# A change to a kernel

A Trainium2 kernel in raw Bass. Each change is traced through the code before it is run; then its result is given, and at the end why.

## The inputs

From the reference program:

~~~python
kernel_name = 'mk_gps_d2_gnn_r8_4cd7da'
~~~

The reference program's inputs, by name, type and shape:

~~~text
x: float32 [1024, 512]
src: int32 [33792]
dst: int32 [33792]
edge_attr_64: float32 [33792, 64]
L0_gnn_Wq: float32 [512, 512]
L0_gnn_bq: float32 [512]
L0_gnn_Wk: float32 [512, 512]
L0_gnn_bk: float32 [512]
L0_gnn_Wv: float32 [512, 512]
L0_gnn_bv: float32 [512]
L0_mix_w_qkv: float32 [512, 1536]
L0_mix_w_out: float32 [512, 512]
L0_mix_b_out: float32 [512]
L0_ffn_switch_w: float32 [16, 512]
L0_ffn_switch_b: float32 [16]
L0_ffn_expert_w: float32 [16, 512, 512]
L0_ffn_expert_b: float32 [16, 512]
L1_gnn_u: float32 [1, 16]
L1_gnn_W1: float32 [576, 1024]
L1_gnn_b1: float32 [1024]
L1_gnn_W2: float32 [1024, 512]
L1_gnn_b2: float32 [512]
L1_mix_base_centers: float32 [8, 16, 64]
L1_mix_center_deltas: float32 [8, 16, 64]
L1_mix_log_scales: float32 [8, 16]
L1_mix_log_amps: float32 [8, 16]
L1_mix_movement_scale_param: float32 [1]
L1_mix_temperature: float32 [1]
L1_mix_qkv_w: float32 [1536, 512]
L1_mix_out_w: float32 [512, 512]
L1_ffn_router_w: float32 [64, 512]
L1_ffn_w1: float32 [256, 512]
L1_ffn_b1: float32 [256]
L1_ffn_w2: float32 [512, 256]
L1_ffn_b2: float32 [512]
~~~

## The kernel

This version passes the check below. Parts that the changes do not touch are left out, as marked.

~~~python
from contextlib import ExitStack
import numpy as np
import concourse.bass as bass
from concourse import mybir
F32 = mybir.dt.float32
F32R = mybir.dt.float32r
I32 = mybir.dt.int32
BF16 = mybir.dt.bfloat16
U32 = mybir.dt.uint32
U16 = mybir.dt.uint16
I16 = mybir.dt.int16
ALU = mybir.AluOpType
ACT = mybir.ActivationFunctionType
AX = mybir.AxisListType.X
P = 128
N = 1024
D = 512
T = N // P
C = D // P
HALF = N // 2
TH = T // 2
# ... lines 22 to 46 left out
HEADS = 8
PAIRS = HEADS // 2
HD = D // HEADS
SPLATS = 16
KROWS = 3 * SPLATS
MROWS = KROWS + 2
# ... lines 53 to 57 left out
K_ID, K_TRI, K_IOTA, K_ONE = 0, 128, 256, 384
# ... lines 59 to 82 left out
def plan_jobs():
    jobs = []
    turn = [0]
    def add(*name, bank=None):
        if bank is None:
            bank = turn[0] % 8
# ... lines 89 to 106 left out
    for i, (name, _) in enumerate(middle_steps()):
# ... lines 108 to 120 left out
    for th in range(2):
# ... lines 122 to 138 left out
        for th in range(2):
# ... lines 140 to 147 left out
    for step in splat_steps():
# ... lines 149 to 158 left out
    for step in attention_steps():
        if step[0] in ("mT", "oU", "oT"):
# ... lines 161 to 169 left out
    for th in range(2):
# ... lines 171 to 175 left out
        for th in range(2):
# ... lines 177 to 187 left out
def splat_steps():
    steps = []
# ... lines 190 to 204 left out
    return steps
def vector_order():
    order, held = [], []
    for step in splat_steps():
        if step[0] == "d2":
            held.append([step, 2])
            continue
        if step[0] in ("p", "V1", "mT"):
# ... lines 213 to 215 left out
            order.append(step)
            continue
        order.append(step)
# ... lines 219 to 223 left out
    return order
def attention_steps():
    steps = []
    lag = 3
# ... lines 228 to 233 stand in the diff
            steps.append(("mT", PAIRS - 1))
# ... lines 235 to 245 stand in the diff
           ("W1a", 0, ("AV", 7)), ("W2a", 1, ("AV", 7)), ("W1b", 0, ("H", 0, 1, 3)),
           ("W2b", 1, ("HW", 0, 1, 3)), ("Lq", 0, ("H", 1, 1, 3)), ("Lk", 1, ("HW", 1, 1, 3)),
           ("Lv", 0, ("p", "q", 3, 1)), ("Lo", 1, ("p", "k", 3, 1)), ("F", 0, ("O", 7, 1))]
ROW_LOADS = [(0, 2), (2, 8), (8, 16)]
GROUPS = [((0, 2), (2, 4), (4, 6), (6, 8)), ((0, 4), (4, 7), (7, 8)), ((0, 2), (2, 4), (4, 8)), ((0, 4), (4, 7), (7, 8))]
def build(nc, a):
    jobs = plan_jobs()
    index = {name: i for i, (name, _) in enumerate(jobs)}
    assert len(index) == len(jobs)
    bank_of = dict(jobs)
    turn_of, seen = {}, [0] * 8
    for name, b in jobs:
        turn_of[name] = seen[b]
        seen[b] += 1
# ... lines 260 to 266 stand in the diff
                             default=None) for name in windex}
    with ExitStack() as ctx:
        def sb(name, shape, dt=F32):
            return ctx.enter_context(nc.sbuf_tensor(name, shape, dt))
        def f32(ap):
            return ap[:].bitcast(F32)
        def sem(name):
            return ctx.enter_context(nc.semaphore(name))
# ... lines 275 to 288 stand in the diff
        bank = ctx.enter_context(nc.psum_tensor("bank", [P, 8, 512], F32))
        iota = kst[:, K_IOTA:K_IOTA + P]
        ident = kst[:, K_ID:K_ID + P]
        tri = kst[:, K_TRI:K_TRI + P]
        ones = kst[:, K_ONE:K_ONE + P]
        edges = arena[:, 0:EDGE_RING * EK * EA].rearrange("p (c k d) -> p c k d", k=EK, d=EA)
        AW = T * D
        xres = arena[:, 0:AW].rearrange("p (t d) -> p t d", t=T)
        scores = arena[:, AW:3 * AW].rearrange("p (t j) -> p t j", t=T)
        nadj = arena[:, 3 * AW:3 * AW + T * NW // 2].bitcast(U16).rearrange("p (t j) -> p t j", t=T)
        counter = arena[:, 4 * AW + P:4 * AW + P + CELLS * EK // 2].bitcast(I16).rearrange("p (r k) -> p r k", k=EK)
        ering = arena[:, AW:AW + WRING * C * D].rearrange("p (w c d) -> p w c d", w=WRING, c=C)
        gath = arena[:, AW:2 * AW].rearrange("p (t d) -> p t d", t=T)
        aggT = arena[0:EA + 1, 2 * AW:2 * AW + N]
        w1e = arena[0:EA + 1, 2 * AW + N:2 * AW + 2 * N]
        pring = arena[:, 3 * AW:4 * AW].rearrange("p (r i) -> p r i", r=4)
        VW = T * HEADS * (HD + 1)
        vone = nc.alloc_sbuf_tensor_at("vone", [P, 2, T, HEADS, HD + 1], F32R, offset=arena_at + 4 * AW)
        pexp = arena[:, AW + 2 * VW:AW + 2 * VW + 3 * 2 * HALF].rearrange("p (r b i) -> p r b i", r=3, b=2)
        otmp = arena[0:HD + 1, AW + 2 * VW + 6 * HALF:AW + 2 * VW + 8 * HALF].rearrange("p (b i) -> p b i", b=2)
        def psplit(r, v):
            if r < 2:
                return slot[0][:, v, 2 * r:2 * r + 2, :]
            return xT[1][:, v, C - 2:C, :]
        tail = arena[:, 4 * AW:4 * AW + 6 * P].rearrange("p (r t e) -> p r t e", r=6, t=T)
        big6 = arena[:, AW:AW + 8 * D].rearrange("p (r t e) -> p r t e", r=8, t=T)
        csquare = gath[:, 0, :]
        flat = xn[:, :, :].rearrange("p t d -> p (t d)")
        at_ = [0]
        def part(words):
            at_[0] += words
            return flat[:, at_[0] - words:at_[0]]
# ... lines 321 to 326 left out
        src16 = part(IDS // 2).bitcast(I16).rearrange("p (c k) -> p c k", k=EK)
        itmp = [flat[:, i * IDS:(i + 1) * IDS].bitcast(I32) for i in range(2)]
        meta = agg[:, :, :].rearrange("p t e -> p (t e)")
# ... lines 330 to 336 stand in the diff
        ey = [wraw[0:CAPR, r, 2 * D:3 * D] for r in range(2)]
        xbT = [wraw[:, r, 3 * D:3 * D + C * CAPR].rearrange("p (c s) -> p c s", c=C) for r in range(2)]
        srci = wraw[:, 1, 0:IDS].bitcast(I32)
        dsti = wraw[:, 1, IDS:2 * IDS].bitcast(I32)
        dstr = wraw[0:NCH, 1, 2 * IDS:2 * IDS + CHUNK].bitcast(I32)
        ends = wraw[0:NCH, 1, 2 * IDS + CHUNK:2 * IDS + CHUNK + SPANS]
# ... lines 343 to 349 stand in the diff
            "p (v c s) -> p v c s", v=3, c=PAIRS)
        stat = cols[:, 0:48].rearrange("p (t s) -> p t s", t=T)
        mv = cols[:, 48:64].rearrange("p (t s) -> p t s", t=T)
        rstd = cols[:, 64:72]
        c_a, c_b, c_c, c_d, c_e, c_f, c_g, c_h = (cols[:, 72 + 8 * i:80 + 8 * i] for i in range(8))
# ... lines 355 to 358 left out
        bias_hl = nc.alloc_sbuf_tensor_at("bias_hl", [P, 2, 2 * C], F32R, offset=arena_at + 4 * (AW + D))
# ... lines 360 to 365 left out
        swP = sb("swP", [P, 2, C, EXPERTS], F32R)
        mneg = [key[0:2 * T, 12 * T:12 * T + P].bitcast(F32R), swP[0:2 * T].rearrange("p v c e -> p (v c e)")]
        b2_fr = [slot[1][0:1, v, 0, :] for v in range(2)]
# ... lines 369 to 374 stand in the diff
        def dram(name, shape, dt=F32):
            return nc.dram_tensor(name, shape, dt, kind="Internal").ap()
        spand = dram("chunk_spans", (NCH, SPANS))
        xbuf = dram("expert_rows", (SLOTS + N, D))
        ybuf = dram("expert_results", (SLOTS, D))
        mdram = dram("row_maxima", (PAIRS, 2, 2, N))
        mm_done = sem("mm_done")
        evicted = [sem(f"evicted{b}") for b in range(8)]
# ... lines 383 to 385 left out
        w_split = sem("w_split")
# ... lines 387 to 435 left out
        bias_added = sem("bias_added")
        rows_added = sem("rows_added")
        par_exp = sem("par_exp")
# ... lines 439 to 444 stand in the diff
        p_lo = sem("p_lo")
        p_used = sem("p_used")
        m_stored = sem("m_stored")
        m_in = sem("m_in")
        o_ready = sem("o_ready")
        gelu_done = sem("gelu_done")
        f_hi = sem("f_hi")
        f_ready = sem("f_ready")
        b2_split = sem("b2_split")
# ... lines 454 to 459 stand in the diff
            eng.wait_ge(evicted[bank_of[name]], turn_of[name] + 1)
        def group_number(layer, g):
            return sum(len(x) for x in GROUPS[:layer]) + g
        def at(*name):
            return bank[:, bank_of[name], :]
        def hl(buf, *where):
            return (buf[(slice(None), 0, *where)], buf[(slice(None), 1, *where)])
# ... lines 467 to 469 left out
        split_jobs = ([("xT", 0, t) for t in range(T)] + [("G", m) for m in range(C)] + [("GK", m) for m in reversed(range(C))]
# ... lines 471 to 477 left out
                      + [("V1", t) for t in range(T)] + [step for step in attention_steps() if step[0] == "oT"]
                      + [("xT", 3, t) for t in range(T)])
        for i, name in enumerate(split_jobs):
# ... lines 481 to 517 left out
        def mirror(eng, v, copy):
            for part_ in range(2):
# ... lines 520 to 524 left out
                ins.then_inc(evicted[bank_of[("GT", part_, v)]], 1)
# ... lines 526 to 541 left out
        def _(sp):
            xv = a["x"].rearrange("(t p) d -> p t d", p=P)
            for i in range(4):
                sp.dma_start(xn[:, 2 * i:2 * i + 2, :], xv[:, 2 * i:2 * i + 2, :]).then_inc(x_in[i], 16)
                if i == 0:
                    sp.dma_start(kst[:, :], a["consts"]).then_inc(const_in, 16)
# ... lines 548 to 566 left out
            def load_weight(name):
                raw, arrived = staging[stage_of[name]], w_in[stage_of[name]]
                dst = raw.rearrange("p (c n) -> p c n", c=C)
                if last_staged[name] is not None:
                    sp.wait_ge(w_split, last_staged[name] + 1)
# ... lines 572 to 596 left out
            sp.dma_start(sbrow[:, :], a["L0_ffn_switch_b"].rearrange("(a e) -> a e", a=1)
                         .to_broadcast([P, EXPERTS])).then_inc(small_in, 16)
# ... lines 599 to 605 left out
            sp.dma_start(xbuf[0:SLOTS].rearrange("(p e) d -> p e d", p=CAPR),
                         rowa[0:CAPR, :].unsqueeze(1).to_broadcast([CAPR, EXPERTS, D])).then_inc(buf_cleared, 16)
# ... lines 608 to 615 left out
            sp.dma_start(rowa, a["L0_gnn_bv"].rearrange("(a d) -> a d", a=1).to_broadcast([P, D])).then_inc(rows_in, 16)
            sp.dma_start(rowb, a["L0_mix_b_out"].rearrange("(a d) -> a d", a=1).to_broadcast([P, D])).then_inc(rows_in, 16)
# ... lines 618 to 621 left out
            def load_rows(group):
                lo, hi = ROW_LOADS[group]
                rows = f32(slot[2 + lo // 8])[0:CAPR, :, :, :].rearrange("p v c d -> p (v c) d")[:, lo % 8:lo % 8 + hi - lo, :]
                sp.dma_start(rows, xbuf[lo * CAPR:hi * CAPR].rearrange("(e p) d -> p e d", p=CAPR)).then_inc(xb_in[group], 16)
# ... lines 626 to 631 left out
            sp.dma_start(par[:, 0:2, :], a["splat_par"]).then_inc(par_in, 16)
            sp.dma_start(ctr[:, 0:2, :, :], a["splat_ctr"]).then_inc(par_in, 16)
            sp.dma_start(par[:, 8, 0:1], a["L1_mix_movement_scale_param"].rearrange("(a b) -> a b", a=1).to_broadcast([P, 1])).then_inc(par_in, 16)
            sp.dma_start(par[:, 8, 1:2], a["L1_mix_temperature"].rearrange("(a b) -> a b", a=1).to_broadcast([P, 1])).then_inc(par_in, 16)
            sp.wait_ge(bias_added, 1)
            sp.dma_start(rowa, a["L1_gnn_b2"].rearrange("(a d) -> a d", a=1).to_broadcast([P, D])).then_inc(rowa_in, 16)
            sp.dma_start(rowb, a["L1_ffn_b2"].rearrange("(a d) -> a d", a=1).to_broadcast([P, D])).then_inc(rowb_in, 16)
# ... lines 639 to 665 left out
            sp.wait_ge(w_split, len(WEIGHTS))
# ... lines 667 to 673 left out
        def _(pool):
# ... lines 675 to 679 left out
            pool.dma_start(base.rearrange("p v c -> p c v"), spand.rearrange("(a c) v -> a c v", a=1).to_broadcast([P, NCH, SPANS])).then_inc(base_in, 16)
            pool.wait_ge(buf_cleared, 16)
            pool.wait_ge(route_ready, 1)
            for t in range(T):
                pool.wait_ge(xn_ready, T + t + 1)
                pool.indirect_dma_start(xbuf, bass.IndirectOffsetOnAxis(ap=idx[:, 0, t:t + 1], axis=0),
                                        xn[:, t, :], None).then_inc(rows_sent, 16)
            for e in range(EXPERTS):
                if e >= 4:
                    emptied(pool, "eY", e - 4)
                pool.dma_start(eb[e % 4], a["L0_ffn_expert_b"][e:e + 1].to_broadcast([CAPR, D])).then_inc(eb_in[e % 4], 16)
# ... lines 691 to 696 left out
                                        bass.IndirectOffsetOnAxis(ap=idx[:, 1, t:t + 1], axis=0)).then_inc(gathered[t], 16)
            pool.wait_ge(rowa_in, 16)
            pool.wait_ge(xn_ready, 3 * T)
            for t in range(T):
# ... lines 701 to 706 stand in the diff
        @blk.tensor
        def _(pe):
            def open_bank(*name):
                if turn_of[name]:
                    pe.wait_ge(evicted[bank_of[name]], turn_of[name])
                return at(*name)
            def close(ins):
                ins.then_inc(mm_done, 1)
            def mm3(out, L, R, start, stop, **kw):
                pe.matmul(out, L[1], R[0], start=start, stop=False, **kw)
                pe.matmul(out, L[0], R[0], start=False, stop=False, **kw)
                return pe.matmul(out, L[0], R[1], start=False, stop=stop, **kw)
            def turn_rows(layer, t):
                pe.wait_ge(xn_ready, layer * T + t + 1)
                o = open_bank("xT", layer, t)
                for c in range(C):
                    ins = pe.transpose(o[:, c * P:(c + 1) * P], xn[:, t, c * P:(c + 1) * P], ident)
                close(ins)
            def xt(t, c):
                return hl(xT[t // TH], c, slice(t % TH * P, t % TH * P + P))
            def sl(s, c, lo=0, hi=D):
                return hl(slot[s], c, slice(lo, hi))
            def product(name, L, R, ks=C, waits=None):
# ... lines 730 to 773 left out
            pe.wait_ge(w_split, windex["mWk"] + 1)
# ... lines 775 to 779 left out
            pe.wait_ge(w_split, windex["mWv"] + 1)
# ... lines 781 to 787 left out
            pe.wait_ge(w_split, windex["mWo"] + 1)
# ... lines 789 to 791 left out
            pe.wait_ge(w_split, windex["mWqT"] + 1)
# ... lines 793 to 796 left out
            def bias_rows(k, first):
                at_ = first + k
                return [bias_hl[:, v, at_:at_ + 1].to_broadcast([P, P]) for v in range(2)]
            pe.wait_ge(w_split, windex["WqT"] + 1)
# ... lines 801 to 803 left out
            pe.wait_ge(w_split, windex["WkT"] + 1)
# ... lines 805 to 818 left out
            def middle(name, chunks):
# ... lines 820 to 822 left out
                elif name[0] == "Q":
                    _, c, th = name
# ... lines 825 to 830 left out
                elif name[0] == "S":
                    _, it, jh = name
# ... lines 833 to 838 left out
                else:
                    t = name[1]
                    if t == 0:
                        pe.wait_ge(w_split, windex["Wv"] + 1)
# ... lines 843 to 883 left out
            for t in range(T + 1):
                if t < T:
                    pe.wait_ge(exp_done, t + 1)
                    for g in range(2):
                        o = open_bank("PT", t, g)
                        for j in range(4):
                            jt = 4 * g + j
                            ins = pe.transpose(o[:, chunk(j)], scores[:, t, jt * P:(jt + 1) * P], ident)
                        close(ins)
                if t > 0:
                    s = t - 1
                    o = open_bank("AV", s)
                    for g in range(2):
                        emptied(pe, "PT", s, g)
                        for j in range(4):
                            jt = 4 * g + j
# ... lines 900 to 909 left out
            for e in range(EXPERTS + 1):
                if e < EXPERTS:
                    for group, (lo, _) in enumerate(ROW_LOADS):
                        if e == lo:
                            pe.wait_ge(xb_in[group], 16)
# ... lines 915 to 936 left out
            pe.wait_ge(blk_ready, 1)
# ... lines 938 to 944 left out
            for hh in range(2):
                for th in range(2):
                    pe.wait_ge(w_split, windex[("W1a", "W1b")[hh]] + 1)
# ... lines 948 to 960 left out
                    pe.wait_ge(w_split, windex[("W2a", "W2b")[hh]] + 1)
# ... lines 962 to 964 left out
            pe.wait_ge(blk_ready, 2)
# ... lines 966 to 969 left out
            def stack(s, c, rows, lo, hi):
                v = slot[s][:, :, :, :].rearrange("p a (b x) d -> p (a b) (x d)", x=2)
                return v[rows, c, lo:hi]
            def krows(b, n):
                return slice(64 * b, 64 * b + n)
            def logits(step):
                _, c, it, jh = step
# ... lines 977 to 983 left out
                for b in range(2):
                    r = krows(b, KROWS)
                    ins = pe.matmul(bank[:, bank_of[step] + b, :], stack(2, c, r, it * P, (it + 1) * P),
                                    stack(3, c, r, jh * HALF, (jh + 1) * HALF), start=True, stop=True)
                close(ins)
            def turn_maxima(step):
# ... lines 990 to 992 left out
                close(pe.transpose(o[0:2 * T, 0:P], mx[:, c % 2].rearrange("p b t -> p (b t)"), ident))
            for step in splat_steps():
                if step[0] == "p":
                    _, side, c, th = step
                    n = "qk".index(side)
                    if c == 0:
                        pe.wait_ge(w_split, windex[("Lq", "Lk")[n]] + 1)
# ... lines 1000 to 1011 stand in the diff
                    turn_maxima(step)
                elif step[0] == "V1":
                    if step[1] == 0:
                        pe.wait_ge(w_split, windex["Lv"] + 1)
                    product(step, lambda k: xt(step[1], k), lambda k: sl(0, k))
            for step in attention_steps():
                if step[0] in ("E", "oU", "oT"):
                    open_bank(*step)
                if step == ("E", 1):
# ... lines 1021 to 1027 left out
                elif step[0] == "oU":
# ... lines 1029 to 1031 left out
                    for b in range(2):
                        for i in range(TH):
                            w = slice(i * (HD + 1), (i + 1) * (HD + 1))
                            ins = pe.transpose(bank[:, b, w], otmp[:, b, chunk(i)], ident[0:HD + 1, 0:HD + 1])
                    close(ins)
                elif step[0] == "oT":
                    c, ih = step[1] // 2, step[1] % 2
                    pe.wait_ge(o_ready, step[1] + 1)
                    for i in range(TH):
                        ins = pe.transpose(bank[:, 0, chunk(i)], xn[:, ih * TH + i, chunk(c)], ident)
                    close(ins)
                elif step[0] == "E":
# ... lines 1044 to 1053 stand in the diff
                    c, ih, jt = unit(n)
                    pe.wait_ge(p_hi[0], n + 1)
                    pe.wait_ge(p_hi[1], n + 1)
                    pe.wait_ge(p_lo, n + 1)
                    for b in range(2):
                        o = bank[0:HD + 1, 6 + b, :]
                        if jt == 0:
                            open_bank("O", n // T, b)
                        V = hl(vone, jt, 2 * c + b)
                        ins = mm3(o, V, [psplit(n % 3, v)[:, b, :] for v in range(2)], jt == 0, jt == T - 1)
                        if jt == T - 1:
                            close(ins)
                    if jt < T - 1:
                        ins.then_inc(p_used, 1)
                elif step[0] == "X3":
                    t = step[1]
                    if t == 0:
                        pe.wait_ge(w_split, windex["Lo"] + 1)
                        for n in (UNITS - 2, UNITS - 1):
                            emptied(pe, "E", n)
                    for g in range(2 * PAIRS):
                        if g % 2 == t // TH:
                            emptied(pe, "oT", g)
# ... lines 1077 to 1112 left out
        def _(act):
            steps = [0]
            def link(ins):
                steps[0] += 1
                ins.then_inc(achain, 1)
                act.wait_ge(achain, steps[0])
            def split_weight(name):
                i = windex[name]
                _, s, after = WEIGHTS[i]
                act.wait_ge(w_in[stage_of[name]], 16 * (place_of[name] + (2 if name == "F" else 1)))
                if after:
                    finished(act, *after)
                act.activation(slot[s][:, 0, :, :].rearrange("p c d -> p (c d)"), staging[stage_of[name]], ACT.Copy).then_inc(w_hi, 1)
            def hi(name, **kw):
                (h, _), src = target(name)
                finished(act, *name)
                act.activation(h, src, kw.pop("func", ACT.Copy), **kw).then_inc(hi_done, 1)
# ... lines 1130 to 1159 left out
            def copy_edges(r, ring):
                act.activation(ecopy[:, r, :, 0:EA], edges[:, ring], ACT.Copy).then_inc(edges_copied, 1)
            emptied(act, "R")
            def middle(i, name):
# ... lines 1164 to 1173 left out
                elif name[0] == "S":
                    _, it, jh = name
                    if (it, jh) == (0, 0):
                        split_weight("Wv")
                        act.wait_ge(small_in, 80)
                        act.activation(swP[:, 0], swT[:, :, :], ACT.Copy).then_inc(router_hi, 1)
                    finished(act, *name)
                    act.activation(scores[:, it, jh * HALF:(jh + 1) * HALF], at(*name), ACT.Identity,
                                   bias=rcol[:, it:it + 1], scale=ATT_SCALE).then_inc(evicted[bank_of[name]], 1)
# ... lines 1183 to 1189 left out
            loads = act.alloc_register("act_edge_loads")
# ... lines 1191 to 1220 left out
            for th in range(2):
# ... lines 1222 to 1226 left out
                act.activation(lT[0][:, th * HALF:(th + 1) * HALF], at("lT", 0, th)[0:EXPERTS, :], ACT.Copy).then_inc(evicted[bank_of[("lT", 0, th)]], 1)
            act.wait_ge(logit_ready, 1)
            act.activation(tail[:, 1], tail[:, 1], ACT.Exp).then_inc(lexp_done, 1)
            for e in range(EXPERTS):
# ... lines 1231 to 1233 left out
                act.activation(xbT[e % 2], at("eT", e)[:, 0:C * CAPR].rearrange("p (c s) -> p c s", c=C), ACT.Copy).then_inc(evicted[bank_of[("eT", e)]], 1)
# ... lines 1235 to 1245 left out
            act.activation(par[:, 2:4, :], par[:, 0:2, :], ACT.Exp).then_inc(par_exp, 1)
            act.activation(par[:, 9, 0:1], par[:, 8, 0:1], ACT.Exp, scale=-1.0).then_inc(par_exp, 1)
# ... lines 1248 to 1258 left out
                    split_weight("W1b")
                    split_weight("W2b")
            split_weight("Lq")
            split_weight("Lk")
# ... lines 1263 to 1277 stand in the diff
                    _, side, c, th = step
                    i = 2 * (2 * c + "qk".index(side)) + th
                    if i == 0:
                        emptied(act, "csq")
# ... lines 1282 to 1289 stand in the diff
                emptied(act, "E", n)
                if n >= 3:
                    used(act, n - 3)
                if n == 0:
                    finished(act, "V1", T - 1)
                act.activation(psplit(n % 3, 0)[:, 1, :], pexp[:, n % 3, 1, :], ACT.Copy).then_inc(p_hi[1], 1)
            act.wait_ge(st_ready, 4 * PAIRS)
            for step in attention_steps():
                if step[0] == "E":
# ... lines 1299 to 1302 left out
                    b = bank_of[step]
                    act.activation(pexp[:, n % 3], bank[:, b:b + 2, :], ACT.Exp).then_inc(evicted[b], 1)
# ... lines 1305 to 1308 left out
                if step[0] == "O" and last_of_group(step[1]):
# ... lines 1310 to 1312 left out
                    for b in range(2):
                        finished(act, "O", g, b)
                        act.activation(otmp[:, b, :], bank[0:HD + 1, 6 + b, :], ACT.Copy).then_inc(evicted[6 + b], 1)
# ... lines 1316 to 1321 left out
            act.activation(rwP[:, 0], rwT, ACT.Copy).then_inc(router_hi, 1)
            for g in range(2):
                deviation(3, g)
            for th in range(2):
# ... lines 1326 to 1330 left out
                act.activation(lT[1][:, th * HALF:(th + 1) * HALF], at("lT", 1, th)[0:E2, :], ACT.Copy).then_inc(evicted[bank_of[("lT", 1, th)]], 1)
            act.wait_ge(logit_ready, 2)
            act.activation(big6[:, 1], big6[:, 1], ACT.Exp).then_inc(lexp_done, 1)
            for f in range(2):
                for th in range(2):
                    name = ("F1", f, th)
                    finished(act, *name)
                    act.activation(xn[:, 2 * f + th, :], at(*name), ACT.Gelu, bias=f1c[:, f:f + 1]).then_inc(evicted[bank_of[name]], 1)
                    emptied(act, *name)
                    act.activation(slot[2][:, 0, 2 * f + th, :], xn[:, 2 * f + th, :], ACT.Copy).then_inc(f_hi, 1)
        @blk.vector
        def _(dve):
            steps = [0]
            def link(ins):
                steps[0] += 1
                ins.then_inc(chain, 1)
                dve.wait_ge(chain, steps[0])
            def split_weight(name):
# ... lines 1349 to 1351 left out
                flat = slot[s][:, :, :, :].rearrange("p v c d -> p v (c d)")
                dve.tensor_tensor(flat[:, 1], staging[stage_of[name]], f32(flat[:, 0]), ALU.subtract).then_inc(w_split, 1)
            def lo(name, bias=None, op=ALU.add):
# ... lines 1355 to 1360 left out
                ins.then_inc(evicted[bank_of[name]], 1)
# ... lines 1362 to 1367 left out
            def normalise(layer, g, src):
# ... lines 1369 to 1371 left out
                for t in range(*GROUPS[layer][g]):
                    dve.tensor_scalar(xn[:, t, :], src(t), mv[:, t, 0:1], rstd[:, t:t + 1], ALU.subtract, ALU.mult).then_inc(xn_ready, 1)
# ... lines 1374 to 1392 left out
            dve.scalar_tensor_tensor(key[:, :], dsti, float(N), srci, ALU.mult, ALU.add).then_inc(keys_ready, 1)
# ... lines 1394 to 1436 left out
            ins.then_inc(evicted[bank_of[("VK",)]], 1)
# ... lines 1438 to 1441 left out
            both = cols[:, 144:152]
# ... lines 1443 to 1451 left out
            dve.tensor_copy(bbcol, at("bb")[:, 0:1]).then_inc(evicted[bank_of[("bb",)]], 1)
# ... lines 1453 to 1457 left out
            dve.tensor_scalar(rcol, rcol, bbcol, ATT_SCALE, ALU.add, ALU.mult).then_inc(evicted[bank_of[("R",)]], 1)
# ... lines 1459 to 1475 left out
            ins.then_inc(evicted[bank_of[("U",)]], 1)
# ... lines 1477 to 1493 left out
            def take(start, half):
# ... lines 1495 to 1498 left out
                dve.tensor_tensor(nodes, bank[0:EA + 1, 6 + half, CELLS:CELLS + WIN], nodes, ALU.add).then_inc(sums_taken, 1)
# ... lines 1500 to 1510 left out
            def middle(i, name):
# ... lines 1512 to 1520 left out
                elif name[0] == "S":
                    if name == ("S", 0, 0):
                        split_weight("Wv")
                        dve.wait_ge(router_hi, 1)
                        dve.tensor_tensor(swP[:, 1], swT[:, :, :], f32(swP[:, 0]), ALU.subtract).then_inc(router_split, 1)
# ... lines 1526 to 1534 left out
            with dve.Fori(0, windows) as w:
# ... lines 1536 to 1546 left out
                dve.tensor_scalar(base[:, 0, :], base[:, 0, :], float(WIN), float(N), ALU.add, ALU.min).then_inc(window_moved, 1)
# ... lines 1548 to 1555 left out
            dve.sem_inc(all_taken, 1)
            dve.wait_ge(all_taken, 1)
            link(dve.memset(negc, NEG))
            def mean_features(g):
# ... lines 1560 to 1564 left out
                dve.tensor_tensor(agg[:, g * TH:(g + 1) * TH, :], o[:, :, 0:EA], count.to_broadcast([P, TH, EA]), ALU.mult).then_inc(evicted[bank_of[("segT", g)]], 1)
            def mask(t):
# ... lines 1567 to 1570 left out
                dve.tensor_scalar(c_a[:, t:t + 1], c_c[:, t:t + 1], -1.0, None, ALU.mult).then_inc(masked, 1)
# ... lines 1572 to 1586 left out
            for t in range(T):
                finished(dve, "XB", t)
                dve.tensor_tensor(xres[:, t, :], at("XB", t), xres[:, t, :], ALU.add).then_inc(evicted[bank_of[("XB", t)]], 1)
            for t in range(T - 4, T):
                emptied(dve, "XB", t)
            for t in range(T + 1):
# ... lines 1593 to 1597 left out
                if t > 0:
# ... lines 1599 to 1602 left out
                    dve.scalar_tensor_tensor(xres[:, s, :], at("AV", s), c_d[:, s:s + 1], xres[:, s, :], ALU.mult, ALU.add).then_inc(evicted[bank_of[("AV", s)]], 1)
# ... lines 1604 to 1616 left out
            def before(Z, tot, cum, n):
# ... lines 1618 to 1621 left out
                ins.then_inc(evicted[bank_of[("tot" + n,)]], 1)
                emptied(dve, "tot" + n)
                dve.tensor_tensor(Z, cum, Z, ALU.add).then_inc(evicted[bank_of[("cum" + n,)]], 1)
                emptied(dve, "cum" + n)
            L, X, OH, Y = tail[:, 0], tail[:, 1], tail[:, 2], tail[:, 3]
# ... lines 1627 to 1630 left out
            dve.tensor_tensor(L, at("rt0")[:, 0:P].rearrange("p (t e) -> p t e", t=T),
                              sbrow[:, :].unsqueeze(1).to_broadcast([P, T, EXPERTS]), ALU.add).then_inc(evicted[bank_of[("rt0",)]], 1)
            emptied(dve, "rt0")
            link(dve.tensor_reduce(c_a, L, AX, ALU.max))
            dve.tensor_tensor(X, L, over_e(c_a, EXPERTS), ALU.subtract).then_inc(logit_ready, 1)
# ... lines 1636 to 1646 left out
            Z = tail[:, 4]
# ... lines 1648 to 1664 left out
            for t in range(T):
                dve.scalar_tensor_tensor(xres[:, t, :], xn[:, t, :], c_e[:, t:t + 1], xres[:, t, :], ALU.mult, ALU.add).then_inc(res_ready, 1)
            for e in range(EXPERTS):
# ... lines 1668 to 1671 left out
                dve.tensor_tensor(ey[e % 2], at("eY", e)[0:CAPR, :], eb[e % 4], ALU.add).then_inc(evicted[bank_of[("eY", e)]], 1)
            split_weight("W1a")
            split_weight("W2a")
            for g in range(2):
                finished(dve, "aggT", g)
                dve.tensor_copy(aggT[0:EA, g * HALF:(g + 1) * HALF], at("aggT", g)[0:EA, :]).then_inc(evicted[bank_of[("aggT", g)]], 1)
            dve.memset(aggT[EA:EA + 1, :], 1.0).then_inc(blk_ready, 1)
# ... lines 1679 to 1707 left out
            link(dve.tensor_scalar(par[:, 2, :], par[:, 2, :], 1e-4, 2.0, ALU.max, ALU.min))
            link(dve.tensor_tensor(par[:, 4, :], par[:, 2, :], par[:, 2, :], ALU.mult))
            link(dve.tensor_scalar(par[:, 4, :], par[:, 4, :], 1e-8, None, ALU.add))
            link(dve.reciprocal(par[:, 4, :], par[:, 4, :]))
            link(dve.tensor_scalar(par[:, 4, :], par[:, 4, :], -0.5, None, ALU.mult))
            link(dve.tensor_scalar(par[:, 6, :], par[:, 3, :], 0.02, None, ALU.is_gt))
            link(dve.tensor_tensor(par[:, 7, :], par[:, 6, :], par[:, 3, :], ALU.mult))
            link(dve.tensor_scalar(par[:, 8, 1:2], par[:, 8, 1:2], 0.1, None, ALU.max))
            link(dve.reciprocal(par[:, 8, 1:2], par[:, 8, 1:2]))
            link(dve.tensor_scalar(par[:, 6, :], par[:, 7, :], par[:, 8, 1:2], None, ALU.mult))
            link(dve.tensor_tensor(par[:, 6, :], par[:, 6, :], par[:, 7, :], ALU.mult))
            link(dve.tensor_scalar(par[:, 9, 0:1], par[:, 9, 0:1], 1.0, None, ALU.add))
            link(dve.reciprocal(par[:, 9, 0:1], par[:, 9, 0:1]))
# ... lines 1721 to 1735 stand in the diff
                        lo(("H", hh, th, m), bias=0.0, op=ALU.max)
                    if hh == 0 and th == 0:
                        for t in range(TH, T):
                            lo(("xT", 2, t))
# ... lines 1740 to 1743 left out
                    for t in range(TH):
# ... lines 1745 to 1751 left out
                        dve.tensor_tensor(xres[:, s, :], at(*name), xres[:, s, :], ALU.add).then_inc(evicted[bank_of[name]], 1)
                if hh == 0:
                    split_weight("W2b")
            split_weight("Lk")
            finished(dve, "csq")
            dve.scalar_tensor_tensor(par[:, 5, :], at("csq")[:, 0:PAIRS], 0.25, par[:, 4, :], ALU.mult, ALU.mult).then_inc(evicted[bank_of[("csq",)]], 1)
            def weights(step):
# ... lines 1759 to 1770 stand in the diff
            def maxima(step):
                c = step[1]
                finished(dve, *step)
                if c:
# ... lines 1775 to 1777 left out
                dve.scalar_tensor_tensor(mneg[1], o, -1.0, f32(mneg[0]), ALU.mult, ALU.subtract).then_inc(evicted[0], 1)
            for step in vector_order():
                if step == ("p", "k", PAIRS - 1, 1):
                    split_weight("Lv")
                elif step[0] == "d2":
                    weights(step)
                elif step[0] == "L":
                    _, c, it, jh = step
                    finished(dve, *step)
                    b = bank_of[step]
                    dve.tensor_reduce(mxh[:, c % 2, jh, :, it:it + 1], bank[:, b:b + 2, :], AX, ALU.max).then_inc(evicted[b], 1)
                    if (it, jh) == (T - 1, 1):
                        emptied(dve, "L", c, it, 0)
# ... lines 1791 to 1794 left out
                elif step[0] == "mT":
                    maxima(step)
                elif step[0] == "V1":
                    if step[1] == 0:
# ... lines 1799 to 1819 stand in the diff
                    used(dve, n - 3)
                if n == 0:
                    finished(dve, "V1", T - 1)
                dve.tensor_copy(psplit(n % 3, 0)[:, 0, :], pexp[:, n % 3, 0, :]).then_inc(p_hi[0], 1)
            def p_low(n):
                dve.wait_ge(p_hi[0], n + 1)
                dve.wait_ge(p_hi[1], n + 1)
                dve.tensor_tensor(psplit(n % 3, 1), pexp[:, n % 3], f32(psplit(n % 3, 0)), ALU.subtract).then_inc(p_lo, 1)
# ... lines 1828 to 1835 stand in the diff
                    p_high(step[1])
                    if step[1] >= 1:
                        p_low(step[1] - 1)
                    if step[1] == UNITS - 1:
                        p_low(UNITS - 1)
                if step == ("E", 3 * UNITS // 4):
                    split_weight("Lo")
            split_weight("F")
            for t in range(T):
                finished(dve, "X3", t)
                dve.tensor_tensor(xres[:, t, :], at("X3", t), xres[:, t, :], ALU.add).then_inc(evicted[bank_of[("X3", t)]], 1)
                emptied(dve, "X3", t)
                link(moments(t, xres[:, t, :]))
                if t in (3, 6, 7):
                    variance(3, (3, 6, 7).index(t))
                if t == 5:
                    normalise(3, 0, lambda t: xres[:, t, :])
                if t == 6:
                    dve.wait_ge(router_hi, 2)
                    dve.tensor_tensor(rwP[:, 1], rwT, f32(rwP[:, 0]), ALU.subtract).then_inc(router_split, 1)
# ... lines 1856 to 1864 left out
            dve.tensor_tensor(b2_fr[1], rowb[0:1, :], f32(b2_fr[0]), ALU.subtract).then_inc(b2_split, 1)
            L, X, O1, O2, OS, Y, Z, W = (big6[:, i] for i in range(8))
            finished(dve, "rt1")
            dve.tensor_copy(L, at("rt1").rearrange("p (t e) -> p t e", t=T)).then_inc(evicted[bank_of[("rt1",)]], 1)
            emptied(dve, "rt1")
            link(dve.tensor_reduce(c_a, L, AX, ALU.max))
            dve.tensor_tensor(X, L, over_e(c_a, E2), ALU.subtract).then_inc(logit_ready, 1)
# ... lines 1872 to 1913 left out
def kernel(**inputs):
# ... lines 1915 to 1935 left out
    laid["dst_rows"] = given["dst"].reshape(NCH, CHUNK)
    par = np.zeros((2, 64, 2, PAIRS), np.float32)
    for v, name in enumerate(("L1_mix_log_scales", "L1_mix_log_amps")):
# ... lines 1939 to 1944 stand in the diff
    nc = bacc.Bacc("TRN2", target_bir_lowering=False, num_devices=1)
    arrays, aps = {}, {}
    for name, shape, dt in SHAPES:
        arrays["in_" + name] = np.ascontiguousarray(laid[name])
        aps[name] = nc.dram_tensor("in_" + name, shape, dt, kind="ExternalInput").ap()
    aps["out"] = nc.dram_tensor("out_x", (N, D), F32, kind="ExternalOutput").ap()
# ... lines 1951 to 1953 left out
~~~

## The check

Each version is built for the chip and then run in the instruction-level simulator with its race detector on. The run must end, and the outputs must be finite and agree with the reference within bounds. A version can fail by a data race, a semaphore race, a deadlock, NaN or inf, wrong values, a read of memory that it has not written, or a refusal by the build. The simulator fills memory that was never written with NaN and refuses most reads of bytes that still belong to an earlier tile. The race detector takes semaphore waits and drains, with what follows from them, as order. Queue order serves between TensorE's matmuls and transposes, except in the row-tile case below; on another engine it does not order a compute instruction's write after an earlier compute instruction's read, whatever the distance. It also counts as data races, when nothing orders them, two engines on one PSUM bank and 32-partition quadrant, reads included; two matmuls from different row tiles of one tiling mode into one bank and quadrant; and two Pool instructions in which different Q7 cores both read or both write the same 16 partitions, the cores being counted from each operand's start partition. A wait on an engine's compute instruction covers its earlier compute instructions. Most reads of SBUF or PSUM bytes last written under another tensor's name are refused, padding included.

## Change 1, to the kernel above

~~~diff
--- before.py
+++ after.py
@@ -228,6 +228,8 @@
     for n in range(UNITS + lag):
         if n < UNITS:
             steps.append(("E", n))
+        if n >= lag and (n - lag) % T == 0 and n >= lag + 2 * T and (n - lag) // T - 2 != 2 * PAIRS - 3:
+            steps.append(("oT", (n - lag) // T - 2))
         if n >= lag:
             steps.append(("O", n - lag))
         if n == 1:
@@ -235,11 +237,13 @@
         group, place = divmod(n - lag, T)
         if group > 0 and place == 2:
             steps.append(("oU", group - 1))
-        if group > 0 and place == 4 and group - 1 != 2 * PAIRS - 3:
+        if group > 0 and place == 3:
+            steps.append(("oN", group - 1))
+        if group == 2 * PAIRS - 1 and place == 4:
             steps.append(("oT", group - 1))
         if n == UNITS + lag - 2:
             steps.append(("oT", 2 * PAIRS - 3))
-    return steps + [("X3", 0), ("oU", 2 * PAIRS - 1), ("X3", 1), ("X3", 2), ("oT", 2 * PAIRS - 1)] + [
+    return steps + [("X3", 0), ("oU", 2 * PAIRS - 1), ("oN", 2 * PAIRS - 1), ("X3", 1), ("X3", 2), ("oT", 2 * PAIRS - 1)] + [
         ("X3", t) for t in range(3, T)]
 WEIGHTS = [("mWk", 1, None), ("mWv", 3, None), ("mWo", 1, ("GK", 0)), ("mWqT", 3, ("VK",)),
            ("WqT", 0, ("M", 3)), ("WkT", 2, ("B", 3)), ("Wv", 3, ("Q", 3, 1)),
@@ -260,7 +264,7 @@
     windex = {name: i for i, (name, _, _) in enumerate(WEIGHTS)}
     stage_of, place_of, loads = {}, {}, [0] * 4
     for name, _, _ in WEIGHTS:
-        stage_of[name] = {"W1a": 2, "W2a": 3}.get(name, (loads[0] + loads[1]) % 2)
+        stage_of[name] = {"W1a": 2, "W2a": 3, "F": 0}.get(name, (loads[0] + loads[1]) % 2)
         place_of[name] = loads[stage_of[name]]
         loads[stage_of[name]] += 1
     last_staged = {name: max([i for i, (o, _, _) in enumerate(WEIGHTS[:windex[name]]) if stage_of[o] == stage_of[name]],
@@ -275,14 +279,17 @@
         xn = sb("xn", [P, T, D])
         arena_at = -(-nc.sbuf_base // 32) * 32
         arena = sb("arena", [P, 4 * T * D + 6 * P])
+        wraw_at = -(-nc.sbuf_base // 32) * 32
         wraw = sb("wraw", [P, 2, C * D])
         slot = [sb(f"slot{i}", [P, 2, C, D], F32R) for i in range(4)]
         xT = [sb(f"xT{i}", [P, 2, C, HALF], F32R) for i in range(2)]
+        kst_at = -(-nc.sbuf_base // 32) * 32
         kst = sb("kst", [P, K_COLS])
         dstf = sb("dstf", [P, NCH, EK])
         key = sb("key", [P, IDS], I32)
         rows = sb("rows", [P, NW])
         rowa, rowb = rows[:, 0:D], rows[:, D:2 * D]
+        agg_at = -(-nc.sbuf_base // 32) * 32
         agg = sb("agg", [P, T, EA])
         cols = sb("cols", [P, 176])
         idx = sb("idx", [P, 2, T], U32)
@@ -330,7 +337,11 @@
         base = meta[:, 0:SPANS * NCH].rearrange("p (c v) -> p v c", v=SPANS)
         plan = meta[0:1, SPANS * NCH:(SPANS + 1) * NCH + 4].bitcast(I32)
         sums = rows[0:EA + 1, :]
-        qsq = xn[:, :, :].rearrange("p (r v a) d -> p r v (a d)", r=2, v=2)
+        raw_sq = xn[:, :, :].rearrange("p (r v) d -> p r v d", v=2)
+        split_sq = nc.alloc_sbuf_tensor_at("split_sq", [P, 4, 2, 2, HALF], F32R, offset=arena_at + 4 * AW)
+        centers = [nc.alloc_sbuf_tensor_at("centers_hi", [P, PAIRS, P], F32R, offset=arena_at + 4 * 4 * AW),
+                   nc.alloc_sbuf_tensor_at("centers_lo", [P, PAIRS, P], F32R, offset=agg_at)]
+        onesblk = nc.alloc_sbuf_tensor_at("ones_blocks", [P, P], F32R, offset=kst_at + 4 * K_IOTA)
         staging = [wraw[:, 0, :], wraw[:, 1, :]] + [xn[:, TH * i:TH * (i + 1), :].rearrange("p t d -> p (t d)") for i in range(2)]
         xb = [f32(slot[2 + e // 8])[0:CAPR, e % 8 // C, e % C, :] for e in range(EXPERTS)]
         eb = [wraw[0:CAPR, r % 2, r // 2 * D:(r // 2 + 1) * D] for r in range(4)]
@@ -343,7 +354,6 @@
         half_ends = wraw[0:NCH, 1, 2 * IDS + CHUNK + 8:2 * IDS + CHUNK + 16]
         dst_halves = dstr.rearrange("p (h e) -> p h e", h=HALVES)
         cblk = agg[:, :, :].rearrange("p (c a) e -> p c (a e)", c=PAIRS)
-        onesblk = kst[:, K_IOTA:K_IOTA + P]
         mxh = key[:, 0:8 * T].bitcast(F32).rearrange("p (c j b t) -> p c j b t", c=2, j=2, b=2)
         wdump = arena[:, AW:AW + D]
         ctr = dstf[:, :, :].rearrange("p c k -> p (c k)")[:, 0:3 * PAIRS * SPLATS].rearrange(
@@ -369,6 +379,7 @@
         one_fr = slot[1][0:1, 0, 1, 0:P]
         rwP = slot[3][:, :, :, 0:E2]
         lT = [wraw[0:(EXPERTS, E2)[n], 1, 0:N] for n in range(2)]
+        lone_keys = nc.alloc_sbuf_tensor_at("lone_keys", [P, 2, N], F32R, offset=wraw_at + 4 * C * D)
         rwT = wraw[:, 0, 0:C * E2].rearrange("p (c e) -> p c e", c=C)
         par = dstf[:, :, :].rearrange("p c k -> p (c k)")[:, 192:192 + 10 * PAIRS].rearrange("p (r c) -> p r c", c=PAIRS)
         mx = key[:, 8 * T:12 * T].bitcast(F32).rearrange("p (c b t) -> p c b t", c=2, b=2)
@@ -439,6 +450,12 @@
         par_in = sem("par_in")
         blk_ready = sem("blk_ready")
         st_ready = sem("st_ready")
+        keys_zeroed = sem("lone_keys_zeroed")
+        keys_copied = sem("lone_keys_copied")
+        keys_alone = sem("keys_alone")
+        sq_hi = sem("squares_hi")
+        sq_lo = sem("squares_lo")
+        wh_ready = sem("weights_hi")
         mx_ready = sem("mx_ready")
         vone_set = sem("vone_set")
         p_hi = [sem(f"p_hi{b}") for b in range(2)]
@@ -454,6 +471,11 @@
         rw_in = sem("rw_in")
         y_ready = sem("y_ready")
         out_sent = sem("out_sent")
+        def side_number(step):
+            _, side, c, th = step
+            return 4 * c + 2 * "qk".index(side) + th
+        def side_step(kind, i):
+            return (kind, "qk"[i // 2 % 2], i // 4, i % 2)
         def finished(eng, *name):
             eng.wait_ge(mm_done, index[name] + 1)
         def emptied(eng, *name):
@@ -701,6 +723,21 @@
                 pool.tensor_tensor(xres[:, t, :], xres[:, t, :], xn[:, t, :], ALU.add).then_inc(rows_added, 1)
                 pool.wait_ge(rows_added, 2 * t + 1)
                 pool.tensor_tensor(xres[:, t, :], xres[:, t, :], rowa, ALU.add).then_inc(rows_added, 1)
+            for i in range(4 * PAIRS):
+                pool.wait_ge(sq_hi, i + 1)
+                pool.tensor_tensor(split_sq[:, i % 4, 1], raw_sq[:, i % 4], f32(split_sq[:, i % 4, 0]), ALU.subtract).then_inc(sq_lo, 1)
+            pool.wait_ge(w_split, windex["Lv"] + 1)
+            pool.wait_ge(sq_lo, 4 * PAIRS)
+            pool.memset(f32(lone_keys)[64:128], 0.0).then_inc(keys_zeroed, 1)
+            pool.wait_ge(keys_zeroed, 1)
+            for c in range(PAIRS):
+                finished(pool, "L", c, T - 1, 1)
+                if c >= 2:
+                    finished(pool, "E", 2 * T * (c - 1) - 1)
+                both = slot[3][0:64, c // 2, 2 * (c % 2):2 * (c % 2) + 2, :].rearrange("p a i -> p (a i)")
+                pool.tensor_copy(lone_keys[0:64, c % 2, :], both.bitcast(F32)).then_inc(keys_copied, 1)
+                pool.wait_ge(keys_copied, c + 1)
+                pool.memset(both.bitcast(F32), 0.0).then_inc(keys_alone, 1)
             for i in range(4):
                 pool.wait_ge(f_hi, i + 1)
                 pool.tensor_tensor(slot[2][:, 1, i, :], xn[:, i, :], f32(slot[2][:, 0, i, :]), ALU.subtract).then_inc(f_ready, 1)
@@ -1000,12 +1037,12 @@
                     product(step, lambda k: sl(n, k, c * P, c * P + P), lambda k: hl(xT[th], k))
                 elif step[0] == "d2":
                     _, side, c, th = step
-                    g = 2 * c + "qk".index(side)
-                    emptied(pe, "p", side, c, th)
+                    i = side_number(step)
+                    pe.wait_ge(sq_lo, i + 1)
                     o = open_bank(*step)
-                    w = slice(th * HALF, (th + 1) * HALF)
-                    pe.matmul(o, onesblk, qsq[:, g % 2, 1, w], start=True, stop=False)
-                    close(pe.matmul(o, cblk[:, c, :], qsq[:, g % 2, 0, w], start=False, stop=True))
+                    pe.matmul(o, onesblk[:, :], split_sq[:, i % 4, 0, 1], start=True, stop=False)
+                    pe.matmul(o, onesblk[:, :], split_sq[:, i % 4, 1, 1], start=False, stop=False)
+                    close(mm3(o, [at_[:, c, :] for at_ in centers], [split_sq[:, i % 4, v, 0] for v in range(2)], False, True))
                 elif step[0] == "L":
                     logits(step)
                 elif step[0] == "mT":
@@ -1044,10 +1081,11 @@
                     n = step[1]
                     c, ih, jt = unit(n)
                     pe.wait_ge(m_in, 64 * (c + 1))
-                    for b in range(2):
-                        r = krows(b, MROWS)
-                        ins = pe.matmul(bank[:, bank_of[step] + b, :], stack(3, c, r, jt * P, (jt + 1) * P),
-                                        stack(2, c, r, ih * HALF, (ih + 1) * HALF), start=True, stop=True)
+                    pe.wait_ge(keys_alone, c + 1)
+                    w, every = slice(jt * P, (jt + 1) * P), slice(0, P)
+                    for b, keys in enumerate((lone_keys[:, c % 2, w], stack(3, c, every, jt * P, (jt + 1) * P))):
+                        ins = pe.matmul(bank[:, bank_of[step] + b, :], keys,
+                                        stack(2, c, every, ih * HALF, (ih + 1) * HALF), start=True, stop=True)
                     close(ins)
                 elif step[0] == "O":
                     n = step[1]
@@ -1263,15 +1301,16 @@
             for step in splat_steps():
                 if step[0] == "p":
                     _, side, c, th = step
-                    g = 2 * c + "qk".index(side)
+                    i = side_number(step)
                     finished(act, *step)
-                    if c > 0:
-                        finished(act, "d2", side, c - 1, th)
-                    if g == 0:
+                    if i >= 4:
+                        finished(act, *side_step("d2", i - 4))
+                    if i == 0:
                         act.wait_ge(rows_added, 2 * T)
-                    w = slice(th * HALF, (th + 1) * HALF)
-                    act.activation(qsq[:, g % 2, 0, w], at(*step), ACT.Copy)
-                    act.activation(qsq[:, g % 2, 1, w], at(*step), ACT.Square).then_inc(evicted[bank_of[step]], 1)
+                    act.activation(raw_sq[:, i % 4, 0], at(*step), ACT.Copy)
+                    act.activation(raw_sq[:, i % 4, 1], at(*step), ACT.Square).then_inc(evicted[bank_of[step]], 1)
+                    emptied(act, *step)
+                    act.activation(split_sq[:, i % 4, 0], raw_sq[:, i % 4], ACT.Copy).then_inc(sq_hi, 1)
                     if step == ("p", "q", PAIRS - 1, 1):
                         split_weight("Lv")
                 elif step[0] == "d2":
@@ -1282,8 +1321,13 @@
                     finished(act, *step)
                     if i >= 4:
                         act.wait_ge(st_ready, i - 3)
-                    act.activation(pring[:, i % 4, 0:HALF], at(*step), ACT.Exp,
+                    w = pring[:, i % 4, 0:HALF]
+                    act.activation(w, at(*step), ACT.Exp,
                                    bias=par[:, 5, c:c + 1], scale=par[:, 4, c:c + 1]).then_inc(evicted[bank_of[step]], 1)
+                    emptied(act, *step)
+                    if side == "q":
+                        link(act.activation(w, w, ACT.Identity, scale=par[:, 6, c:c + 1]))
+                    act.activation(pring[:, i % 4, HALF:2 * HALF].bitcast(F32R), w, ACT.Copy).then_inc(wh_ready, 1)
                 elif step[0] == "V1":
                     hi(step)
             def p_high(n):
@@ -1721,15 +1765,17 @@
             link(dve.tensor_scalar(par[:, 9, 0:1], par[:, 9, 0:1], 0.1, None, ALU.mult))
             link(dve.scalar_tensor_tensor(ctr[:, 2], ctr[:, 1], par[:, 9, 0:1], ctr[:, 0], ALU.mult, ALU.add))
             link(dve.memset(cblk, 0.0))
-            link(dve.memset(onesblk, 0.0))
+            link(dve.memset(f32(onesblk), 0.0))
             for b in range(2):
                 r = slice(64 * b, 64 * b + 64)
                 for j in range(3):
                     w = slice(64 * b + SPLATS * j, 64 * b + SPLATS * (j + 1))
                     dve.tensor_scalar(cblk[r, :, w], ctr[r, 2], -2.0, None, ALU.mult)
-                link(dve.memset(onesblk[r, 64 * b:64 * b + KROWS], 1.0))
+                link(dve.memset(f32(onesblk)[r, 64 * b:64 * b + KROWS], 1.0))
             flat = cblk.rearrange("p c r -> p (c r)")
-            dve.tensor_tensor(csquare, flat, flat, ALU.mult).then_inc(blk_ready, 1)
+            link(dve.tensor_tensor(csquare, flat, flat, ALU.mult))
+            link(dve.tensor_copy(centers[0][:, :, :], cblk))
+            dve.tensor_tensor(centers[1][:, :, :], cblk, f32(centers[0]), ALU.subtract).then_inc(blk_ready, 1)
             for hh in range(2):
                 for th in range(2):
                     for m in range(C):
@@ -1759,12 +1805,9 @@
                 _, side, c, th = step
                 n = "qk".index(side)
                 i = 2 * (2 * c + n) + th
-                emptied(dve, *step)
+                dve.wait_ge(wh_ready, i + 1)
                 w = pring[:, i % 4, 0:HALF]
                 wh = pring[:, i % 4, HALF:2 * HALF].bitcast(F32R)
-                if side == "q":
-                    link(dve.tensor_scalar(w, w, par[:, 6, c:c + 1], None, ALU.mult))
-                link(dve.tensor_copy(wh, w))
                 dst = slot[2 + n][:, c // 2, 2 * (c % 2) + th, :]
                 col = (K_LOQ, K_LOK)[n]
                 dve.scalar_tensor_tensor(dst, f32(wh), kst[:, col:col + 1], w, ALU.mult, ALU.add).then_inc(st_ready, 1)
@@ -1799,21 +1842,21 @@
                         dve.memset(f32(vone)[:, 0, :, :, HD:HD + 1], 1.0)
                         dve.memset(f32(vone)[:, 1, :, :, HD:HD + 1], 0.0).then_inc(vone_set, 1)
                     lo(step)
-            def normalise_group(g):
+            def normalise_head(g, b):
                 finished(dve, "oU", g)
                 c, ih = g // 2, g % 2
-                for b in range(2):
-                    o = bank[:, b, 0:TH * (HD + 1)].rearrange("p (t m) -> p t m", t=TH)
-                    r = c_a[:, b * TH:(b + 1) * TH]
-                    link(dve.reciprocal(r.unsqueeze(2), o[:, :, HD:HD + 1]))
-                    h = 2 * c + b
-                    ins = dve.tensor_tensor(xn[:, ih * TH:(ih + 1) * TH, h * HD:(h + 1) * HD], o[:, :, 0:HD],
-                                            r.unsqueeze(2).to_broadcast([P, TH, HD]), ALU.mult)
-                    if b == 0:
-                        link(ins)
-                ins.then_inc(evicted[0], 1)
-                emptied(dve, "oU", g)
-                dve.sem_inc(o_ready, 1)
+                o = bank[:, b, 0:TH * (HD + 1)].rearrange("p (t m) -> p t m", t=TH)
+                r = c_a[:, b * TH:(b + 1) * TH]
+                link(dve.reciprocal(r.unsqueeze(2), o[:, :, HD:HD + 1]))
+                h = 2 * c + b
+                ins = dve.tensor_tensor(xn[:, ih * TH:(ih + 1) * TH, h * HD:(h + 1) * HD], o[:, :, 0:HD],
+                                        r.unsqueeze(2).to_broadcast([P, TH, HD]), ALU.mult)
+                if b == 0:
+                    link(ins)
+                else:
+                    ins.then_inc(evicted[0], 1)
+                    emptied(dve, "oU", g)
+                    dve.sem_inc(o_ready, 1)
             def p_high(n):
                 emptied(dve, "E", n)
                 if n >= 3:
@@ -1828,8 +1871,8 @@
             for step in attention_steps():
                 if step[0] == "mT":
                     maxima(step)
-                elif step[0] == "oU":
-                    normalise_group(step[1])
+                elif step[0] in ("oU", "oN"):
+                    normalise_head(step[1], int(step[0] == "oN"))
                 elif step[0] == "oT":
                     lo(step)
                 if step[0] == "E":
@@ -1939,6 +1982,7 @@
         by_pair = given[name].reshape(PAIRS, 2, SPLATS)
         for j in range(3):
             par[:, SPLATS * j:SPLATS * (j + 1), v, :] = by_pair.transpose(1, 2, 0)
+    par[:, KROWS:, 1, :] = -100.0
     laid["splat_par"] = par.reshape(P, 2, PAIRS)
     laid["splat_ctr"] = np.stack([given[name].reshape(PAIRS, 2, SPLATS, HD).transpose(1, 3, 0, 2).reshape(P, PAIRS, SPLATS)
                                   for name in ("L1_mix_base_centers", "L1_mix_center_deltas")], axis=1)
~~~

### Trace

1. Hunks in order.
- `attention_steps`: `oT` moves later, new `oN` steps.
- `stage_of`: F goes to stage 0.
- Allocation: `wraw_at`, `kst_at`, `agg_at` recorded.
- New tensors: `raw_sq` on xn, `split_sq` on arena words AW..3AW, `centers_hi` at 4AW, `centers_lo` on agg, `ones_blocks` on kst, `lone_keys` on wraw row 1.
- Six semaphores, `side_number`, `side_step`.
- Pool: square low parts, lone keys, zeroing of slot[3] rows 0-63.
- PE: d2 becomes five F32R matmuls; E uses 128 rows.
- ACT: writes `raw_sq`, `split_sq`, scales and copies `pring`.
- DVE: constants, `weights`, `normalise_head`.
- Host: amplitude rows 48-63 become -100.

2. Attention order. With lag 3, n-lag=16 gives `oT` 0, 24 gives 1, and 48 gives 4. At 56 the value 5 is excluded; it arrives at n=UNITS+1. Group 7, place 4 gives `oT` 6, and the tail gives 7. All eight appear once. Bank 0 sees oU(0) at place 2 of group 1, oT(0) at place 0 of group 2, then oU(1) at place 2. `normalise_head(g,1)` at place 3 raises `o_ready` before any `oT` g. oU 6, oT 6, oT 5 keep the dependency. The b=0 half links both writes; the b=1 half carries `evicted[0]`. PE and ACT dispatch by printed names. Whether `plan_jobs` ignores `oN` is in lines left out; the printed lines do not decide it.

3. Stages. The alternation gives Lq 1, Lk 0, Lv 1, Lo 0, and F would have been 1. F now shares stage 0 with Lo, whose split `last_staged` waits for. Does F collide with `rwT` in `wraw[:, 0, ...]`? A wait `sp.wait_ge(w_split, len(WEIGHTS))` stands before the last SP lines, but the load itself is left out. No fault is printed.

4. Sizes. `split_sq` is 4·2·2·512 = 8192 words = 2·AW, so it ends exactly at `pring`. `centers_hi` is 512 of the 768 words past 4AW. `cblk` has (a e)=128 per pair, so EA is 64 and agg is 512 words, equal to `centers_lo`. `lone_keys` is 2048 words, equal to C·D. Nothing overruns.

5. Constants. `csquare` is linked, then `centers[0]` is copied from `cblk` and linked, then `centers[1]` is written over `cblk` element by element and raises `blk_ready` to 2. The input bytes were last written as agg and the output bytes are later read as `centers_lo`, so the names hold. `ones_blocks` is memset whole under its own name, then its ones are set with a link. PE waits for `blk_ready` 2 before these stages.

6. Squares, i=0: ACT waits for p and for `rows_added`, writes both halves of `raw_sq[0]`, waits on `emptied`, then writes `split_sq[:,0,0]` as [P,2,512]. Pool waits `sq_hi` 1 and writes the low part; PE waits `sq_lo` 1. For i=4, ACT waits on d2 0, which itself waited for Pool, so `raw_sq` and `split_sq` slots are free. At i=15, slot 3 is protected by d2 11. The product is Σsquare(hi+lo) plus three centre terms, the same distance less only the low·low term. One start=True opens the group.

7. Does slot 0 of `split_sq` hit `csquare` at AW? The csq matmul precedes p 0 on PE, and ACT waits for p 0. The Trainium skill's tensor-engine page says matmuls complete in program order. Closed.

8. `pring`: ACT waits `st_ready` i-3, runs Exp, waits `emptied`, scales in place with `link` for q, and copies to the upper half. DVE waits `wh_ready` i+1, which covers both halves. `par[:,6]` precedes `par[:,5]` on DVE and ACT waits on csq for the latter. Closed.

9. Rows 48-63. Amplitude exp(-100) fails the `> 0.02` test, so `par[:,6]` is 0 and query weights there are 0. The key side has zero centres and zero `onesblk` columns, so its weights stay finite. Query rows 48 and 49 are then filled with maxima, guarded by `m_in`. Rows 50-63 add 0. L still reads only KROWS.

10. Lone keys. Pool waits for Lv's split, which frees stage 1, and for all `sq_lo`. It zeroes 64:128 and waits, copies 0:64 for pair c, waits `keys_copied`, then zeroes slot[3] rows 0-63. L(c,7,1) has finished by then. The stack view maps c to `[c//2, 2*(c%2)..]`, matching `both`. For c=2 the ring waits on E 15, the last of pair 0; for c=3 on E 31. E 32 needs `keys_alone` 3, which needs only E 15, so no cycle forms. Different start partitions shift Pool cores, since the check counts the cores from each operand's start partition, but each pair here is separated by a semaphore.

11. E: head 0 uses `lone_keys` with zeros in 64-127; head 1 uses slot[3] with zeros in 0-63. Both contract 128 written rows into separate banks, giving each head alone. `lT[1]` rewrites wraw row 1 only after attention, under wraw and read as wraw.

12. `vone` also starts at AW and runs 8320 words over all four `split_sq` slots. The DVE memset at V1 0 stands directly after `if step[1] == 0:` with no wait of its own. Can d2 15 still be reading? That depends on `splat_steps` and `vector_order`, whose bodies are partly left out. The old code gives a hint: `vone`'s last 128 words overlap `pring[0]`, used by i=12, so V1 already had to be late. If V1 fills the gaps of the last L pair, DVE has waited for an L job issued behind d2 15, which covers PE's reads and hence Pool and ACT. ACT's own `vone` writes wait for V1 on PE. This stays open but no printed line shows a violation.

13. Weighing. The ring, centre, lone-key and order chains all close. The riskiest access is the `vone` memset over `split_sq`; a race there is the leading alternative, then a job mismatch from `oN`. For the new slot ring itself, `finished(act, *side_step("d2", i - 4))` closes reuse. The forecast is a pass, with reservation for the lines left out.

Verdict before the run: it passes the check (chance of passing: 68 in 100).

### Result

The version passed the check. It also gave the right result on a Trainium2 chip.

## Why change 1 passed

A near version failed with a data race:

~~~text
RaceCondition: Serialization hazard (Pool instruction with Q7 core 4 writing SBUF partitions 64-79 then Pool instruction with Q7 core 0 writing SBUF partitions 64-79): the earlier instruction is Pool instruction #73 and engine Pool is only synchronized with Pool instructions through #69 when the current instruction issues; two Q7 cores both reading, or both writing, the same 16 SBUF partitions at the same time can corrupt data and hang the Pool engine (seen on trn2 hardware). Make the Pool engine wait for the earlier instruction's completion before it issues the current one.
Earlier instruction:
[cut]
~~~

From that version to this one:

~~~diff
--- before.py
+++ after.py
@@ -728,4 +728,5 @@
                 pool.tensor_tensor(split_sq[:, i % 4, 1], raw_sq[:, i % 4], f32(split_sq[:, i % 4, 0]), ALU.subtract).then_inc(sq_lo, 1)
             pool.wait_ge(w_split, windex["Lv"] + 1)
+            pool.wait_ge(sq_lo, 4 * PAIRS)
             pool.memset(f32(lone_keys)[64:128], 0.0).then_inc(keys_zeroed, 1)
             pool.wait_ge(keys_zeroed, 1)
~~~

The change puts Pool instructions with different start partitions next to each other. Each square subtraction starts at partition 0, so core 4 writes partitions 64-79. `pool.memset(f32(lone_keys)[64:128], 0.0)` starts at 64, so core 0 writes 64-79. `pool.wait_ge(sq_lo, 4 * PAIRS)` makes Pool wait for all 16 subtractions first.

The near version lacks only that line, and its message names these cores and partitions. Instruction #73 is likely the sixteenth subtraction. Before it, `pool.wait_ge(sq_hi, 16)` proves only that ACT passed d2 11, whose PE wait was `sq_lo` 12. That leaves four subtractions uncovered, matching #70 to #73, with #69 the last one covered. The wait on Lv's split does not cover them either.

The next change of start, to `pool.tensor_copy(lone_keys[0:64, ...])`, is behind `pool.wait_ge(keys_zeroed, 1)`. The later copies and memsets all start at 0, so each core keeps its own partitions.

The deciding rule comes from the message and the stated check: two Pool instructions in which different cores write the same 16 partitions need a completion wait. The GPSIMD page adds that consecutive Pool instructions are no barrier between cores. The fixed version also ran correctly on the chip; the near version on a chip was not run.

The trace in hindsight. The forecast was right. Step 10 decided it: it lists the waits for "all `sq_lo`" and says the pairs with different start partitions are separated by a semaphore. It did not work out that core 4 and core 0 would both write partitions 64-79, and step 13 put the greatest risk on the `vone` memset instead. Steps 2, 3 and 12 rested partly on left-out lines: how `plan_jobs` treats `oN`, the load of `rwT`, and the order in `vector_order`. The pass shows that the simulator met no fault in these places; the order behind the `vone` memset remains unprinted.

To carry over. When a change adds a Pool instruction with another start partition, count the Q7 cores from each start and check that Pool waits for the completion of the last earlier instruction on those partitions, since a ring's reuse waits may stop several instructions short.
